# A change to a kernel

A Trainium2 kernel in raw Bass. Each change is traced through the code before it is run; then its result is given, and at the end why.

## The inputs

The reference program's inputs, by name, type and shape:

~~~text
x: float32 [32, 112, 256]
ctx_1024: float32 [32, 375, 256]
g_xattn: float32 [1]
g_ffn: float32 [1]
L0_xattn_Wq: float32 [64, 256]
L0_xattn_bq: float32 [64]
L0_xattn_Wk: float32 [64, 256]
L0_xattn_bk: float32 [64]
L0_xattn_Wv: float32 [256, 256]
L0_xattn_bv: float32 [256]
L0_ffn_Wr: float32 [256, 8]
L0_ffn_norm_w: float32 [8, 256]
L0_ffn_Wg: float32 [8, 256, 512]
L0_ffn_Wu: float32 [8, 256, 512]
L0_ffn_Wd: float32 [8, 512, 256]
L0_ffn_f_norm: float32 [256]
L0_ffn_fWg: float32 [256, 128]
L0_ffn_fWu: float32 [256, 128]
L0_ffn_fWd: float32 [128, 256]
~~~

## The kernel

This version passes the check below. Parts that the changes do not touch are left out, as marked.

~~~python
import numpy as np
import concourse.bass as bass
from concourse import mybir
from contextlib import ExitStack
F32 = mybir.dt.float32
F32R = mybir.dt.float32r
I32 = mybir.dt.int32
U32 = mybir.dt.uint32
ALU = mybir.AluOpType
ACT = mybir.ActivationFunctionType
AX = mybir.AxisListType
B, S, H, C = 32, 112, 256, 375
KC = C // 3
QK = 64
E, F, FB = 8, 512, 128
E2 = E + 2
CAP = 1024
N = B * S
G = 4
UNIT = 256
COLS = E * CAP // 128
FCOLS = 32
TABLE = COLS + FCOLS
UNITS = 48
PAY = 272
W_FB, W_INV, W_NONE = H + E, H + E + 1, H + E + 2
DUMMY = UNIT
LN_EPS, RMS_EPS = 1e-5, 1e-6
class Chain:
    def __init__(self, engine, sem):
        self.engine, self.sem, self.n = engine, sem, 0
    def put(self, ins):
        ins.then_inc(self.sem, 1)
        self.n += 1
    def link(self, ins):
        self.put(ins)
        self.engine.wait_ge(self.sem, self.n)
    def wait(self):
        self.engine.wait_ge(self.sem, self.n)
    def restart(self):
        if self.n:
            self.engine.wait_ge(self.sem, self.n)
            self.engine.sem_clear(self.sem)
            self.n = 0
def settle(engine, sem):
    engine.sem_inc(sem, 1)
class Counts:
    def __init__(self, engine, j):
        self.engine, self.j, self.kept = engine, j, {}
# ... lines 50 to 55 left out
    def wait(self, sem, a, c):
        v = self(a, c)
        if not isinstance(v, int) or v > 0:
            self.engine.wait_ge(sem, v)
def build(nc, x, ctx_rows, g2, wqT, bq, wkT, bk, wvT, bv, wr, norms, wg, wu, wd, fwg, fwu, fwd, out):
    stack = ExitStack()
    with stack:
        def sb(name, shape, dt=F32):
            return stack.enter_context(nc.sbuf_tensor(name, shape, dt))
        def sem(name):
            return stack.enter_context(nc.semaphore(name))
        payload = nc.dram_tensor("payload", [N, PAY], F32).ap()
        ident = sb("ident", [128, 128])
        before = sb("before", [S, S])
        ones = sb("ones", [128, 128])
# ... lines 71 to 73 left out
        iota_f = sb("iota_f", [128, 128])
        rev8 = sb("rev8", [S, E])
        ids = sb("ids", [S, G])
        ids_i = sb("ids_i", [S, G], I32)
        dummy_i = sb("dummy_i", [128, 2], I32)
        dummy_f = sb("dummy_f", [128, 2])
# ... lines 80 to 82 left out
        tg = sb("tg", [128, 2])
        wq_sb = sb("wq_sb", [128, 2, QK])
        wk_sb = sb("wk_sb", [128, 2, QK])
        wv_sb = sb("wv_sb", [128, 2, H])
        wr_sb = sb("wr_sb", [128, 2, E])
        bq_sb = sb("bq_sb", [QK, 1])
        bk_sb = sb("bk_sb", [QK, 1])
        bv_sb = sb("bv_sb", [S, H])
        x_sb = sb("x_sb", [S, 4, H])
        ctx_sb = sb("ctx_sb", [KC, 4, 3, H])
        stat1 = sb("stat1", [S, 2, 6])
# ... lines 94 to 96 left out
        y_sb = sb("y_sb", [S, 2, H])
        yT = sb("yT", [128, 2, S])
        ctxT = sb("ctxT", [128, 2, C])
        kpT = sb("kpT", [QK, C])
        qpT = sb("qpT", [QK, S])
        z_sb = sb("z_sb", [KC, 2, 3, S])
        avT = sb("avT", [128, 2, S])
        xb = sb("xb", [S, 2, H])
        x1 = sb("x1", [S, 2, H])
        stat2 = sb("stat2", [S, 2, 6])
        mv2 = sb("mv2", [S, 2, 2])
# ... lines 108 to 111 left out
        zs = sb("zs", [KC, S])
# ... lines 113 to 125 left out
        carry2 = sb("carry2", [S, E2], F32R)
# ... lines 127 to 141 left out
        lc_i = sb("lc_i", [S, 2, G * 3], I32)
        lc = sb("lc", [S, 2, G * 3])
        hot_lo = sb("hot_lo", [S, G * 3, 128], F32R)
        hot_col = sb("hot_col", [S, G * 3, TABLE], F32R)
        table = sb("table", [128, TABLE])
        gidx_f = sb("gidx_f", [128, TABLE])
        gidx = sb("gidx", [128, TABLE], I32)
        empty = sb("empty", [128, TABLE])
        sidx = sb("sidx", [128, TABLE], I32)
# ... lines 151 to 182 left out
        bank = [stack.enter_context(nc.psum_tensor(f"bank{i}", [128, 512], F32)) for i in range(8)]
        ps_c0, ps_c1 = bank[0], bank[1]
        ps_q, ps_k, ps_s, ps_v, ps_o, ps_r = bank[2:8]
        r_logit = ps_r[0:S, 0:E]
        r_pos = ps_r[0:S, 32:32 + G * E].rearrange("p (g e) -> p g e", e=E)
        r_pos2 = ps_r[0:S, 64:64 + G * E2].rearrange("p (g e) -> p g e", e=E2)
        r_tab = ps_r[:, 128:128 + TABLE]
        r_tot = ps_r[:, 256:256 + E + 2]
        names = ("const_in wts_in w_aff c_gp c_dve c_tanh dve_own act_own pool_own "
                 "st1 rs1_ok y_ok yT_ps c0_ps c1_ps yT_ok c0_ok c1_ok kp_ps qp_ps kp_ok qp_ok s_ps z_ok "
                 "av_ps av_ok o_ps x1_ok st2 rs3_ok h_ok base_ok zs_ok inv_ok inv_rd hT_ps hT_ok lg_ps lg_ok "
                 "top_ok ex_ok pos_ps pos_rd cnt2_ok pos2_ps pos2_rd wd_ok hot_ok tab_ps tab_ok ext_out "
                 "tot_ps plan_ok fill_out raw_gu raw_dn gu_hi gu_split wd_hi wd_split gT_ps gT_hi gT_ok wi_ok hw_ok yo_ok yo_free "
                 "dn_ps settled").split()
        s = {n: sem(n) for n in names}
        x_in = [sem(f"x_in{i}") for i in range(4)]
# ... lines 199 to 209 left out
        LAST = B // G - 1
        N_CONST = 8
        def groups(engine, body, between=None, before_tail=None, first=0, loop=(2, 7), last=LAST + 3):
            for j in range(first, loop[0]):
                body(j)
            if between:
                between()
            with engine.Fori(loop[0], loop[1]) as j:
                body(j)
            if before_tail:
                before_tail()
            for j in range(loop[1], last):
                body(j)
        def there(j, k, off):
            return not isinstance(j, int) or 0 <= G * j + k + off < B
        def group_there(j, off):
            return not isinstance(j, int) or 0 <= j + off <= LAST
        block = stack.enter_context(nc.Block())
        @block.sync
        def _(sp):
            with nc.allow_non_contiguous_dma(reason="small constants"):
                sp.dma_start(gates[:], g2.rearrange("(o a) -> o a", o=1).to_broadcast([128, 2])).then_inc(s["const_in"], 16)
                sp.dma_start(bq_sb[:], bq.rearrange("(p o) -> p o", o=1)).then_inc(s["const_in"], 16)
                sp.dma_start(bk_sb[:], bk.rearrange("(p o) -> p o", o=1)).then_inc(s["const_in"], 16)
                sp.dma_start(bv_sb[:], bv.rearrange("(o a) -> o a", o=1).to_broadcast([S, H])).then_inc(s["const_in"], 16)
            sp.dma_start(wv_sb[:], wvT.rearrange("(k p) d -> p k d", p=128)).then_inc(s["const_in"], 16)
            def load_x(row, slot):
                sp.dma_start(x_sb[:, slot, :], x[bass.ds(row, S), :]).then_inc(x_in[slot], 16)
            def load_ctx(ctx_row, slot):
                sp.dma_start(ctx_sb[0:S, slot],
                             ctx_rows[bass.ds(ctx_row, 3 * S), :].rearrange("(p c) d -> p c d", c=3)).then_inc(ctx_in[slot], 16)
                sp.dma_start(ctx_sb[S:KC, slot],
                             ctx_rows[bass.ds(ctx_row + 3 * S, C - 3 * S), :].rearrange("(p c) d -> p c d", c=3)).then_inc(ctx_in[slot], 16)
# ... lines 243 to 264 left out
            def steps(j):
                n = Counts(sp, j)
                for k in range(4):
                    if there(j, k, 3):
                        n.wait(s["av_ps"], 4, k)
                        load_ctx(G * C * j + (k + 3) * C, (k + 3) % 4)
                        n.wait(s["x1_ok"], 4, k)
                        load_x(G * S * j + (k + 3) * S, (k + 3) % 4)
                    if there(j, k, -1):
                        row = G * S * j + (k - 1) * S
                        p = (k - 1) % 2
                        n.wait(s["h_ok"], 4, k)
                        sp.dma_start(payload[bass.ds(row, S), 0:H], h_sb[:, p, :]).then_inc(h_out[p], 16)
                        n.wait(s["base_ok"], 4, k)
                        sp.dma_start(out[bass.ds(row, S), :], base[:, p, :]).then_inc(base_out[p], 16)
                    if k == 0 and group_there(j, -2):
                        n.wait(s["wd_ok"], 1, -1)
                        with nc.allow_non_contiguous_dma(reason="64 B of weights per token"):
                            sp.dma_start(payload[bass.ds(G * S * (j - 2), G * S), H:PAY].rearrange("(g p) c -> p g c", g=G),
                                         extra[:]).then_inc(s["ext_out"], 16)
            def weights(e):
                if not isinstance(e, int) or e > 0:
                    sp.wait_ge(s["gu_split"], e)
                expert_gate_up(e)
                if not isinstance(e, int) or e > 0:
                    sp.wait_ge(s["wd_split"], e)
                expert_down(e)
# ... lines 292 to 303 left out
        def _(pool):
            own = Chain(pool, s["pool_own"])
            gp = nc.gpsimd
            own.put(gp.memset(ones[:], 1.0))
            own.put(gp.iota(iota_i[:], [[1, 128]], 0, 0))
            own.put(gp.iota(ids_i[:], [[S, G]], 1, 1))
            own.put(gp.iota(dummy_i[:], [[128, 2]], N + 1, 1))
            own.put(gp.memset(exph[:], -0.5))
            own.put(gp.memset(mi3[:], 0.0))
# ... lines 313 to 323 left out
            pool.sem_inc(s["yo_free"], 1)
            pool.sem_inc(s["dn_ps"], 1)
            pool.wait_ge(s["c_tanh"], 3)
            def steps(j):
                n = Counts(pool, j)
                for k in range(4):
                    if there(j, k, 2):
                        p = k % 2
                        n.wait(s["st1"], 4, k + 3)
                        settle(pool, s["settled"])
                        own.link(gp.tensor_scalar(arg1[:, p, :], mv1[:, p, 1:2], 1.0, LN_EPS, ALU.mult, ALU.add))
                        gp.tensor_tensor(rs1[:, p, :], arg1[:, p, :], exph[:], ALU.pow).then_inc(s["rs1_ok"], 1)
                    if there(j, k, 0):
                        n.wait(s["z_ok"], 4, k + 1)
                        n.wait(s["o_ps"], 4, k)
                        own.link(gp.tensor_tensor(zs[:], z_sb[:, k % 2, 0, :], z_sb[:, k % 2, 1, :], ALU.add))
                        gp.tensor_tensor(zs[:], zs[:], z_sb[:, k % 2, 2, :], ALU.add).then_inc(s["zs_ok"], 1)
                    if there(j, k, -1):
                        p = (k - 1) % 2
                        n.wait(s["st2"], 4, k)
                        settle(pool, s["settled"])
                        own.link(gp.tensor_scalar(arg3[:, p, 0:1], mv2[:, p, 1:2], 1.0 + RMS_EPS, RMS_EPS * LN_EPS, ALU.mult, ALU.add))
                        gp.tensor_tensor(rs3[:, p, 0:1], arg3[:, p, 0:1], exph[:], ALU.pow).then_inc(s["rs3_ok"], 1)
                        own.link(gp.tensor_scalar(arg3[:, p, 1:2], mv2[:, p, 1:2], 1.0, LN_EPS, ALU.mult, ALU.add))
                        own.link(gp.tensor_tensor(rs3[:, p, 1:2], arg3[:, p, 1:2], exph[:], ALU.pow))
                        n.wait(s["rs3_ok"], 4, k)
                        own.put(gp.tensor_tensor(rs3[:, p, 2:3], arg3[:, p, 0:1], rs3[:, p, 0:1], ALU.mult))
                        own.put(gp.tensor_tensor(ab[:, p, 2:3], mv2[:, p, 0:1], rs3[:, p, 1:2], ALU.mult))
                        own.link(gp.tensor_scalar(ab[:, p, 0:1], rs3[:, p, 1:2], tg[0:S, 1:2], 1.0, ALU.mult, ALU.add))
                        own.link(gp.tensor_scalar(ab[:, p, 1:2], ab[:, p, 2:3], tg[0:S, 1:2], -1.0, ALU.mult, ALU.mult))
                        n.wait(s["inv_rd"], 4, k - 2)
                        gp.tensor_tensor(inv_t[:, p, :], rs3[:, p, 1:2], rs3[:, p, 2:3], ALU.mult).then_inc(s["inv_ok"], 1)
                        n.wait(base_out[p], 32, 16 * ((k - 1) // 2))
                        settle(pool, s["settled"])
                        gp.tensor_scalar(base[:, p, :], x1[:, p, :], ab[:, p, 0:1], ab[:, p, 1:2], ALU.mult, ALU.add).then_inc(s["base_ok"], 1)
                own.restart()
            for t in range(2):
                pool.wait_ge(s["st1"], t + 1)
                own.link(gp.tensor_scalar(arg1[:, t, :], mv1[:, t, 1:2], 1.0, LN_EPS, ALU.mult, ALU.add))
                gp.tensor_tensor(rs1[:, t, :], arg1[:, t, :], exph[:], ALU.pow).then_inc(s["rs1_ok"], 1)
            own.restart()
            groups(pool, steps)
            pool.wait_ge(s["plan_ok"], 1)
            pool.wait_ge(s["ext_out"], 16 * (B // G))
            pool.wait_ge(s["fill_out"], 16)
            for p in range(2):
                pool.wait_ge(h_out[p], 16 * B // 2)
                pool.wait_ge(base_out[p], 16 * B // 2)
            def gather(u, col):
                own.put(gp.tensor_copy(sidx_u[:, bass.ds(u, 1), :].rearrange("p o c -> p (o c)"), sidx[:, bass.ds(col, 2)]))
                own.link(gp.tensor_copy(gidx_now[:], gidx[:, bass.ds(col, 2)]))
                for i in range(2):
                    gp.indirect_dma_start(out=hg[:, i, :], out_offset=None, in_=payload,
                                          in_offset=bass.IndirectOffsetOnAxis(ap=gidx_now[:, i:i + 1], axis=0)).then_inc(hg_in[i], 16)
# ... lines 378 to 405 left out
                pool.sem_inc(s["yo_free"], 1)
# ... lines 407 to 412 left out
        def _(act_e):
            sc = nc.scalar
            act_e.wait_ge(s["const_in"], 16 * N_CONST)
            sc.activation(tg[:], gates[:], ACT.Tanh).then_inc(s["c_tanh"], 1)
            act_e.wait_ge(s["c_tanh"], 1)
            sc.activation(wv_sb[:], wv_sb[:], ACT.Copy, scale=tg[:, 0:1]).then_inc(s["c_tanh"], 1)
            sc.activation(bv_sb[:], bv_sb[:], ACT.Copy, scale=tg[0:S, 0:1]).then_inc(s["c_tanh"], 1)
            def head(n, k, off):
                c = k + off + 1
                n.wait(s["c1_ps"], 4, c)
                sc.activation(ctxT[:, 1, :], ps_c1[:, 0:C], ACT.Copy).then_inc(s["c1_ok"], 1)
                n.wait(s["yT_ps"], 4, c)
                sc.activation(yT[:], ps_q[:, 0:2 * S].rearrange("p (k q) -> p k q", k=2), ACT.Copy).then_inc(s["yT_ok"], 1)
            def proj(n, k, off):
                c = k + off + 1
                n.wait(s["kp_ps"], 4, c)
# ... lines 429 to 431 left out
            def steps(j):
                n = Counts(act_e, j)
                for k in range(4):
                    if there(j, k, 0):
                        n.wait(s["s_ps"], 4, k + 1)
                        n.wait(s["zs_ok"], 4, k - 1)
                        sc.activation(z_sb[:, k % 2], ps_s[0:KC, 0:3 * S].rearrange("p (c q) -> p c q", c=3),
                                      ACT.Sigmoid, scale=1.0 / float(np.sqrt(QK))).then_inc(s["z_ok"], 1)
                    if there(j, k, -2):
                        n.wait(s["hT_ps"], 4, k - 1)
                        sc.activation(hT[:], ps_v[:, 2 * S:4 * S].rearrange("p (k q) -> p k q", k=2), ACT.Copy).then_inc(s["hT_ok"], 1)
                    if k == 2 and group_there(j, -1):
                        n.wait(s["top_ok"], 1, 0)
                        sc.activation(sg[:, 0, :], expo[:], ACT.Sigmoid)
                        sc.activation(sg[:, 1, :], expo[:], ACT.Sigmoid, scale=-1.0).then_inc(s["ex_ok"], 1)
                    if there(j, k, 0):
                        n.wait(s["av_ps"], 4, k + 1)
                        sc.activation(avT[:], ps_v[:, 0:2 * S].rearrange("p (k q) -> p k q", k=2), ACT.Copy).then_inc(s["av_ok"], 1)
                    if there(j, k, 1):
                        proj(n, k, 1)
                    if there(j, k, 2):
                        head(n, k, 2)
# ... lines 454 to 457 left out
            def split_gate_up(q, count):
                act_e.wait_ge(s["raw_gu"], count(48))
                for k in range(2):
                    sc.activation(wg_sb[q][:, 0, k, :], raw_g[:, k, :], ACT.Copy, scale=raw_n[:, k:k + 1])
                    last = sc.activation(wu_sb[q][:, 0, k, :], raw_u[:, k, :], ACT.Copy, scale=raw_n[:, k:k + 1])
                last.then_inc(s["gu_hi"], 1)
            def split_down(q, count):
                act_e.wait_ge(s["raw_dn"], count(16))
                sc.activation(wd_sb[q][:, 0], raw_d[:], ACT.Copy).then_inc(s["wd_hi"], 1)
# ... lines 467 to 471 left out
            def next_hT(u1):
                act_e.wait_ge(s["gT_ps"], u1)
                sc.activation(hgT[:, 0, :], bank[0][:], ACT.Copy).then_inc(s["gT_hi"], 1)
# ... lines 475 to 502 left out
        def _(dve):
            own = Chain(dve, s["dve_own"])
            v = nc.vector
            dve.sem_inc(s["yo_ok"], 1)
# ... lines 507 to 517 left out
            def stats1(n, k, off):
                slot, p = (k + off) % 4, (k + off) % 2
                n.wait(x_in[slot], 16, 16 * ((k + off) // 4 + 1))
                own.link(v.bn_stats(stat1[:, p, :], x_sb[:, slot, :]))
                v.bn_aggr(mv1[:, p, :], stat1[:, p, :]).then_inc(s["st1"], 1)
            def normal1(n, k, off):
                slot, p = (k + off) % 4, (k + off) % 2
                n.wait(s["rs1_ok"], 4, k + off + 1)
                v.tensor_scalar(y_sb[:, p, :], x_sb[:, slot, :], mv1[:, p, 0:1], rs1[:, p, :],
                                ALU.subtract, ALU.mult).then_inc(s["y_ok"], 1)
            def ctx_half(n, k, off):
                n.wait(s["c0_ps"], 4, k + off + 1)
                v.tensor_copy(ctxT[:, 0, :], ps_c0[:, 0:C]).then_inc(s["c0_ok"], 1)
            def top2():
                rev = rev8[:].unsqueeze(1).to_broadcast([S, G, E])
                own.link(v.tensor_reduce(out=m12[:, 0, :], in_=logit[:], axis=AX.X, op=ALU.max))
                src = logit
                for i in range(2):
                    mx = m12[:, i, :].unsqueeze(2).to_broadcast([S, G, E])
                    own.link(v.tensor_tensor(eq[:], src[:], mx, ALU.is_equal))
                    own.link(v.tensor_tensor(eq[:], eq[:], rev, ALU.mult))
                    own.link(v.tensor_reduce(out=mi3[:, :, i], in_=eq[:], axis=AX.X, op=ALU.max))
                    own.link(v.tensor_tensor(oh[:, :, i, :], rev, mi3[:, :, i:i + 1].to_broadcast([S, G, E]), ALU.is_equal))
                    if i == 0:
                        own.link(v.scalar_tensor_tensor(rest[:], oh[:, :, 0, :], -1e30, logit[:], ALU.mult, ALU.add))
                        own.link(v.tensor_reduce(out=m12[:, 1, :], in_=rest[:], axis=AX.X, op=ALU.max))
                        src = rest
                own.link(v.tensor_tensor(rest[:], logit[:], m12[:, 0, :].unsqueeze(2).to_broadcast([S, G, E]), ALU.subtract))
                own.put(v.tensor_tensor(expo[:].rearrange("p (g e) -> p g e", e=E), rest[:],
                                        inv_g[:].unsqueeze(2).to_broadcast([S, G, E]), ALU.mult))
                own.link(v.tensor_copy(extra[:, :, E + 1], inv_g[:]))
                v.tensor_tensor(cnt[:], oh[:, :, 0, :], oh[:, :, 1, :], ALU.add).then_inc(s["top_ok"], 1)
            def carry_on(total, counts, n_e, ok_sem, n):
                own.link(v.tensor_reduce(out=csum[:, 0:n_e], in_=counts[:].bitcast(F32).rearrange("p g e -> p e g"), axis=AX.X, op=ALU.add))
                own.link(v.tensor_tensor(total[:, 0:n_e], total[:, 0:n_e].bitcast(F32), csum[:, 0:n_e], ALU.add))
            def one_pos(n, src, psem, rsem, dst):
                n.wait(s[psem], 1, 0)
                v.tensor_tensor(pm[:], oh[:], src.unsqueeze(2).to_broadcast([S, G, 2, E]), ALU.mult).then_inc(s[rsem], 1)
                n.wait(s[rsem], 1, 0)
                own.link(v.tensor_reduce(out=dst, in_=pm[:], axis=AX.X, op=ALU.add))
# ... lines 558 to 566 left out
            def slots(n):
# ... lines 568 to 570 left out
                own.link(v.tensor_tensor(slot_i[:].rearrange("p (g c) -> p g c", c=3), cpos[:], pen[:], ALU.add))
                own.put(v.tensor_single_scalar(lc_i[:, 0, :], slot_i[:], 127, ALU.bitwise_and))
                own.link(v.tensor_single_scalar(lc_i[:, 1, :], slot_i[:], 7, ALU.logical_shift_right))
                own.link(v.tensor_copy(lc[:], lc_i[:]))
                n.wait(s["ex_ok"], 1, 0)
                own.link(v.reciprocal(ex[:], sg[:, 1, :]))
                own.link(v.tensor_tensor(ex[:], ex[:], sg[:, 0, :], ALU.mult))
# ... lines 578 to 581 left out
                own.link(v.tensor_scalar(den[:, 0, :], den[:, 1, :], tg[0:S, 1:2], None, ALU.mult))
                v.tensor_tensor(extra[:, :, 0:E], wnum[:], den[:, 0, :].unsqueeze(2).to_broadcast([S, G, E]),
                                ALU.mult).then_inc(s["wd_ok"], 1)
            def hots(n):
                for i in range(G * 3):
                    own.put(v.tensor_scalar(hot_lo[:, i, :], iota_f[0:S, :], lc[:, 0, i:i + 1], None, ALU.is_equal))
                    ins = v.tensor_scalar(hot_col[:, i, :], iota_f[0:S, 0:TABLE], lc[:, 1, i:i + 1], ids[:, i // 3:i // 3 + 1],
                                          ALU.is_equal, ALU.mult)
                    if i < G * 3 - 1:
                        own.put(ins)
                    else:
                        ins.then_inc(s["hot_ok"], 1)
                own.wait()
                n.wait(s["hot_ok"], 1, -1)
            def steps(j):
                n = Counts(dve, j)
                for k in range(4):
                    if there(j, k, 2):
                        stats1(n, k, 2)
                    if there(j, k, -1):
                        p, slot = (k - 1) % 2, (k - 1) % 4
                        n.wait(s["o_ps"], 4, k)
                        own.link(v.scalar_tensor_tensor(xb[:, p, :], bv_sb[:], ps_o[0:S, H:H + 1], x_sb[:, slot, :], ALU.mult, ALU.add))
                        n.wait(s["base_ok"], 4, k - 2)
                        v.tensor_tensor(x1[:, p, :], ps_o[0:S, 0:H], xb[:, p, :], ALU.add).then_inc(s["x1_ok"], 1)
                        n.wait(s["x1_ok"], 4, k)
                        own.link(v.bn_stats(stat2[:, p, :], x1[:, p, :]))
                        v.bn_aggr(mv2[:, p, :], stat2[:, p, :]).then_inc(s["st2"], 1)
                    if k == 1 and group_there(j, -2):
                        n.wait(s["tab_ps"], 1, -1)
                        v.tensor_tensor(table[:], table[:], r_tab, ALU.add).then_inc(s["tab_ok"], 1)
                    if k == 2 and group_there(j, -1):
                        one_pos(n, r_pos, "pos_ps", "pos_rd", pos[:])
                        overflow(n)
                    if k == 3 and group_there(j, -1):
                        n.wait(s["pos2_ps"], 1, 0)
                        own.put(v.tensor_copy(cpos[:, :, 2:3], r_pos2[:, :, E:E + 1]))
                        one_pos(n, r_pos2[:, :, 0:E], "pos2_ps", "pos2_rd", cpos[:, :, 0:2])
                    if there(j, k, 2):
                        normal1(n, k, 2)
                    if there(j, k, -1):
                        n.wait(s["rs3_ok"], 4, k)
                        n.wait(h_out[p], 32, 16 * ((k - 1) // 2))
                        v.tensor_scalar(h_sb[:, p, :], x1[:, p, :], mv2[:, p, 0:1], rs3[:, p, 0:1],
                                        ALU.subtract, ALU.mult).then_inc(s["h_ok"], 1)
                    if k == 2 and group_there(j, -1):
                        carry_on(carry, cnt, E, None, n)
                    if k == 3 and group_there(j, -1):
                        slots(n)
                        carry_on(carry2, cnt2, E2, None, n)
                    if k == 0 and group_there(j, -2):
                        hots(n)
                        own.link(v.tensor_scalar(ids[:], ids[:], float(G * S), None, ALU.add))
                    if there(j, k, -2):
                        p = k % 2
                        n.wait(s["inv_ok"], 4, k - 1)
                        v.tensor_copy(inv_g[:, (k - 2) % 4:(k - 2) % 4 + 1], inv_t[:, p, :]).then_inc(s["inv_rd"], 1)
                        n.wait(s["lg_ps"], 4, k - 1)
                        v.tensor_copy(logit[:, (k - 2) % 4, :], r_logit).then_inc(s["lg_ok"], 1)
                    if there(j, k, 2):
                        ctx_half(n, k, 2)
                    if k == 1 and group_there(j, -1):
                        n.wait(s["lg_ok"], 4, k - 1)
                        n.wait(s["inv_rd"], 4, k - 1)
                        n.wait(s["ext_out"], 16, -16)
                        top2()
                own.restart()
            n = Counts(dve, 0)
            stats1(n, -2, 2)
            stats1(n, -1, 2)
            normal1(n, -2, 2)
            normal1(n, -1, 2)
            ctx_half(n, -2, 2)
            ctx_half(n, -1, 2)
            own.restart()
            def split_gate_up(q, count):
                dve.wait_ge(s["gu_hi"], count)
                for k in range(2):
                    own.put(v.scalar_tensor_tensor(wg_sb[q][:, 1, k, :], raw_g[:, k, :], raw_n[:, k:k + 1],
                                                   wg_sb[q][:, 0, k, :].bitcast(F32), ALU.mult, ALU.subtract))
                    last = v.scalar_tensor_tensor(wu_sb[q][:, 1, k, :], raw_u[:, k, :], raw_n[:, k:k + 1],
                                                  wu_sb[q][:, 0, k, :].bitcast(F32), ALU.mult, ALU.subtract)
                    if k == 0:
                        own.put(last)
                own.wait()
                last.then_inc(s["gu_split"], 1)
            def split_down(q, count):
                dve.wait_ge(s["wd_hi"], count)
                v.tensor_tensor(wd_sb[q][:, 1], raw_d[:], wd_sb[q][:, 0].bitcast(F32), ALU.subtract).then_inc(s["wd_split"], 1)
            def split_first():
                split_gate_up(0, 1)
                split_down(0, 1)
                own.restart()
            groups(dve, steps, between=split_first)
            dve.wait_ge(s["tab_ok"], B // G)
            own.put(v.tensor_scalar(gidx[:], table[:], 1.0, -1.0, ALU.max, ALU.add))
            own.link(v.tensor_scalar(empty[:], table[:], 0.0, None, ALU.is_equal))
            own.link(v.tensor_tensor(empty[:].rearrange("p (u c) -> p u c", c=2), empty[:].rearrange("p (u c) -> p u c", c=2),
                                     dummy_f[:].unsqueeze(1).to_broadcast([128, TABLE // 2, 2]), ALU.mult))
            own.put(v.scalar_tensor_tensor(sidx[:], table[:], -1.0, empty[:], ALU.add, ALU.add))
            dve.wait_ge(s["tot_ps"], 1)
            own.link(v.tensor_scalar(tot_i[:], r_tot[:, 0:E + 1], float(UNIT - 1), None, ALU.add))
            own.link(v.tensor_single_scalar(tot_i[:], tot_i[:], 8, ALU.logical_shift_right))
# ... lines 685 to 696 left out
            dve.sem_inc(s["plan_ok"], 1)
            own.put(v.tensor_scalar(uhot[:, :, 0:1], begun[:, :, 0:1], -1.0, 1.0, ALU.mult, ALU.add))
            own.link(v.tensor_tensor(uhot[:, :, 1:E + 1], begun[:, :, 0:E], begun[:, :, 1:E + 1], ALU.subtract))
            own.restart()
            def weights_of(u, u16):
                for i in range(2):
                    dve.wait_ge(hg_in[i], u16)
                own.link(v.tensor_tensor(w9[:], hg[:, :, H:W_FB + 1], uhot[:, bass.ds(u, 1), :].to_broadcast([128, 2, E + 1]), ALU.mult))
                own.put(v.tensor_reduce(out=w_next[:], in_=w9[:], axis=AX.X, op=ALU.add))
                own.link(v.tensor_reduce(out=w_exp[:], in_=w9[:, :, 0:E], axis=AX.X, op=ALU.add))
                v.tensor_tensor(wi_next[:], w_exp[:], hg[:, :, W_INV], ALU.mult).then_inc(s["wi_ok"], 1)
            def next_hT(u1):
                dve.wait_ge(s["gT_hi"], u1)
                v.tensor_tensor(hgT[:, 1, :], bank[0][:], hgT[:, 0, :].bitcast(F32), ALU.subtract).then_inc(s["gT_ok"], 1)
# ... lines 711 to 761 left out
        def _(pe):
            t = nc.tensor
            def mm(o, l, r, first, last):
                return t.matmul(o, l, r, start=first, stop=last)
            def transposes(n, k, off):
                slot, p, c = (k + off) % 4, (k + off) % 2, k + off + 1
                n.wait(ctx_in[slot], 32, 32 * ((k + off) // 4 + 1))
                for h, bk_ in enumerate((ps_c0, ps_c1)):
                    n.wait(s[f"c{h}_ok"], 4, c - 1)
                    for i in range(3):
                        last = t.transpose(bk_[:, i * KC:(i + 1) * KC], ctx_sb[:, slot, i, h * 128:(h + 1) * 128], ident[0:KC, 0:KC])
                    last.then_inc(s[f"c{h}_ps"], 1)
                n.wait(s["y_ok"], 4, c)
                n.wait(s["qp_ok"], 4, c - 1)
                for h in range(2):
                    last = t.transpose(ps_q[:, h * S:(h + 1) * S], y_sb[:, p, h * 128:(h + 1) * 128], ident[0:S, 0:S])
                last.then_inc(s["yT_ps"], 1)
            def projections(n, k, off):
                c = k + off + 1
                n.wait(s["c0_ok"], 4, c)
                n.wait(s["c1_ok"], 4, c)
                n.wait(s["kp_ok"], 4, c - 1)
                for h in range(2):
                    last = mm(ps_k[0:QK, 0:C], wk_sb[:, h, :], ctxT[:, h, :], h == 0, h == 1)
                last.then_inc(s["kp_ps"], 1)
                n.wait(s["yT_ok"], 4, c)
                for h in range(2):
                    last = mm(ps_q[0:QK, 2 * S:3 * S], wq_sb[:, h, :], yT[:, h, :], h == 0, h == 1)
                last.then_inc(s["qp_ps"], 1)
            def ranks(n, dst, counts, total, n_e, ok, ps):
                n.wait(s[ok], 1, 0)
                mm(dst, before_r[:], counts[:], True, False)
                for i in range(G - 1):
                    mm(dst[:, i + 1:G, :], ones_r[:, 0:S], counts[:, i, :].unsqueeze(1).to_broadcast([S, G - 1 - i, n_e]), False, False)
                mm(dst, ones_r[:, 0:S], total[:, 0:n_e].unsqueeze(1).to_broadcast([S, G, n_e]), False, True).then_inc(s[ps], 1)
            def steps(j):
                n = Counts(pe, j)
                for k in range(4):
                    if there(j, k, 0):
                        n.wait(s["kp_ok"], 4, k + 1)
                        n.wait(s["qp_ok"], 4, k + 1)
# ... lines 803 to 813 left out
                    if there(j, k, -1):
                        p = (k - 1) % 2
                        n.wait(s["av_ok"], 4, k)
                        n.wait(s["x1_ok"], 4, k - 1)
                        for h in range(2):
                            mm(ps_o[0:S, 0:H], avT[:, h, :], wv_sb[:, h, :], h == 0, h == 1)
                        n.wait(s["zs_ok"], 4, k)
                        mm(ps_o[0:S, H:H + 1], zs[:], ones[0:KC, 0:1], True, True).then_inc(s["o_ps"], 1)
                    if there(j, k, 0):
                        slot = k % 4
                        n.wait(s["z_ok"], 4, k + 1)
# ... lines 825 to 829 left out
                        last.then_inc(s["av_ps"], 1)
                    if k > 0 and group_there(j, -2 if k == 1 else -1):
                        n.wait(s["lg_ok"], 4, min(k - 2, B - 4 * j) if isinstance(j, int) else k - 2)
                    if k == 1 and group_there(j, -2):
                        n.wait(s["hot_ok"], 1, -1)
                        for i in range(3 * G):
                            last = mm(r_tab, hot_lo[:, i, :], hot_col[:, i, :], i == 0, i == 3 * G - 1)
                        last.then_inc(s["tab_ps"], 1)
                    if k == 2 and group_there(j, -1):
                        ranks(n, r_pos, cnt, carry, E, "top_ok", "pos_ps")
                    if k == 3 and group_there(j, -1):
                        ranks(n, r_pos2, cnt2, carry2, E2, "cnt2_ok", "pos2_ps")
                    if there(j, k, 1):
                        projections(n, k, 1)
                    if there(j, k, -2):
                        n.wait(s["hT_ok"], 4, k - 1)
                        n.wait(s["lg_ok"], 4, k - 2)
                        if k == 1 and group_there(j, -2):
                            n.wait(s["tab_ok"], 1, -1)
                        if k == 2 and group_there(j, -1):
                            n.wait(s["pos_rd"], 1, 0)
                        if k == 3 and group_there(j, -1):
                            n.wait(s["pos2_rd"], 1, 0)
                        for h in range(2):
                            last = mm(r_logit, hT[:, h, :], wr_sb[:, h, :], h == 0, h == 1)
                        last.then_inc(s["lg_ps"], 1)
                    if there(j, k, 2):
                        transposes(n, k, 2)
            pe.wait_ge(s["c_dve"], 1)
            pe.wait_ge(s["c_tanh"], 3)
            n = Counts(pe, 0)
            transposes(n, -2, 2)
            projections(n, -1, 1)
            transposes(n, -1, 2)
            groups(pe, steps)
            pe.wait_ge(s["tab_ok"], B // G)
            mm(r_tot[:, 0:E + 1], ones[0:S, :], carry2[:, 0:E + 1].bitcast(F32), True, True).then_inc(s["tot_ps"], 1)
            pe.wait_ge(s["plan_ok"], 1)
            def next_hT(u16):
                for i in range(2):
                    pe.wait_ge(hg_in[i], u16)
                    for h in range(2):
                        last = t.transpose(bank[0][:, h * UNIT + i * 128:h * UNIT + (i + 1) * 128],
                                           hg[:, i, h * 128:(h + 1) * 128], ident[:])
                last.then_inc(s["gT_ps"], 1)
# ... lines 875 to 915 left out
def kernel(**inputs):
# ... lines 917 to 935 left out
    args = [nc.dram_tensor(k, v.shape, mybir.dt.from_np(v.dtype), kind="ExternalInput").ap() for k, v in arrays.items()]
    out = nc.dram_tensor("out", [N + DUMMY, H], F32, kind="ExternalOutput").ap()
# ... lines 938 to 941 left out
~~~

## The check

Each version is built for the chip and then run in the instruction-level simulator with its race detector on. The run must end, and the outputs must be finite and agree with the reference within bounds. A version can fail by a data race, a semaphore race, a deadlock, NaN or inf, wrong values, a read of memory that it has not written, or a refusal by the build. The simulator fills memory that was never written with NaN and refuses most reads of bytes that still belong to an earlier tile.

## Change 1, to the kernel above

~~~diff
--- before.py
+++ after.py
@@ -87,7 +87,7 @@
         wr_sb = sb("wr_sb", [128, 2, E])
         bq_sb = sb("bq_sb", [QK, 1])
         bk_sb = sb("bk_sb", [QK, 1])
-        bv_sb = sb("bv_sb", [S, H])
+        bv_sb = sb("bv_sb", [KC, H])
         x_sb = sb("x_sb", [S, 4, H])
         ctx_sb = sb("ctx_sb", [KC, 4, 3, H])
         stat1 = sb("stat1", [S, 2, 6])
@@ -101,7 +101,6 @@
         qpT = sb("qpT", [QK, S])
         z_sb = sb("z_sb", [KC, 2, 3, S])
         avT = sb("avT", [128, 2, S])
-        xb = sb("xb", [S, 2, H])
         x1 = sb("x1", [S, 2, H])
         stat2 = sb("stat2", [S, 2, 6])
         mv2 = sb("mv2", [S, 2, 2])
@@ -187,12 +186,12 @@
         r_pos = ps_r[0:S, 32:32 + G * E].rearrange("p (g e) -> p g e", e=E)
         r_pos2 = ps_r[0:S, 64:64 + G * E2].rearrange("p (g e) -> p g e", e=E2)
         r_tab = ps_r[:, 128:128 + TABLE]
-        r_tot = ps_r[:, 256:256 + E + 2]
+        r_tot = ps_s[:, 0:E + 2]
         names = ("const_in wts_in w_aff c_gp c_dve c_tanh dve_own act_own pool_own "
                  "st1 rs1_ok y_ok yT_ps c0_ps c1_ps yT_ok c0_ok c1_ok kp_ps qp_ps kp_ok qp_ok s_ps z_ok "
                  "av_ps av_ok o_ps x1_ok st2 rs3_ok h_ok base_ok zs_ok inv_ok inv_rd hT_ps hT_ok lg_ps lg_ok "
-                 "top_ok ex_ok pos_ps pos_rd cnt2_ok pos2_ps pos2_rd wd_ok hot_ok tab_ps tab_ok ext_out "
-                 "tot_ps plan_ok fill_out raw_gu raw_dn gu_hi gu_split wd_hi wd_split gT_ps gT_hi gT_ok wi_ok hw_ok yo_ok yo_free "
+                 "top_ok ex_ok pos_ps pos_rd cnt2_ok pos2_ps pos2_rd wd_ok lc_ok hlo_ok hot_ok carried tab_ps tab_ok ext_out "
+                 "tot_ps plan_ok rows_ok fill_out raw_gu raw_dn gu_hi gu_split wd_hi wd_split gT_ps gT_hi gT_ok wi_ok hw_ok yo_ok yo_free "
                  "dn_ps settled").split()
         s = {n: sem(n) for n in names}
         x_in = [sem(f"x_in{i}") for i in range(4)]
@@ -231,7 +230,7 @@
                 sp.dma_start(gates[:], g2.rearrange("(o a) -> o a", o=1).to_broadcast([128, 2])).then_inc(s["const_in"], 16)
                 sp.dma_start(bq_sb[:], bq.rearrange("(p o) -> p o", o=1)).then_inc(s["const_in"], 16)
                 sp.dma_start(bk_sb[:], bk.rearrange("(p o) -> p o", o=1)).then_inc(s["const_in"], 16)
-                sp.dma_start(bv_sb[:], bv.rearrange("(o a) -> o a", o=1).to_broadcast([S, H])).then_inc(s["const_in"], 16)
+                sp.dma_start(bv_sb[:], bv.rearrange("(o a) -> o a", o=1).to_broadcast([KC, H])).then_inc(s["const_in"], 16)
             sp.dma_start(wv_sb[:], wvT.rearrange("(k p) d -> p k d", p=128)).then_inc(s["const_in"], 16)
             def load_x(row, slot):
                 sp.dma_start(x_sb[:, slot, :], x[bass.ds(row, S), :]).then_inc(x_in[slot], 16)
@@ -306,7 +305,7 @@
             gp = nc.gpsimd
             own.put(gp.memset(ones[:], 1.0))
             own.put(gp.iota(iota_i[:], [[1, 128]], 0, 0))
-            own.put(gp.iota(ids_i[:], [[S, G]], 1, 1))
+            own.put(gp.iota(ids_i[:], [[S, G]], 1 - G * S, 1))
             own.put(gp.iota(dummy_i[:], [[128, 2]], N + 1, 1))
             own.put(gp.memset(exph[:], -0.5))
             own.put(gp.memset(mi3[:], 0.0))
@@ -324,6 +323,13 @@
             pool.sem_inc(s["yo_free"], 1)
             pool.sem_inc(s["dn_ps"], 1)
             pool.wait_ge(s["c_tanh"], 3)
+            def hot_rows(n, half):
+                n.wait(s["lc_ok"], 1, -1)
+                part = 3 * G // 2
+                settle(pool, s["settled"])
+                for i in range(half * part, (half + 1) * part):
+                    last = gp.tensor_scalar(hot_lo[:, i, :], iota_f[0:S, :], lc[:, 0, i:i + 1], None, ALU.is_equal)
+                last.then_inc(s["hlo_ok"], 1)
             def steps(j):
                 n = Counts(pool, j)
                 for k in range(4):
@@ -338,6 +344,8 @@
                         n.wait(s["o_ps"], 4, k)
                         own.link(gp.tensor_tensor(zs[:], z_sb[:, k % 2, 0, :], z_sb[:, k % 2, 1, :], ALU.add))
                         gp.tensor_tensor(zs[:], zs[:], z_sb[:, k % 2, 2, :], ALU.add).then_inc(s["zs_ok"], 1)
+                    if k == 0 and group_there(j, -2) and not there(j, k, -1):
+                        hot_rows(n, 0)
                     if there(j, k, -1):
                         p = (k - 1) % 2
                         n.wait(s["st2"], 4, k)
@@ -356,6 +364,10 @@
                         n.wait(base_out[p], 32, 16 * ((k - 1) // 2))
                         settle(pool, s["settled"])
                         gp.tensor_scalar(base[:, p, :], x1[:, p, :], ab[:, p, 0:1], ab[:, p, 1:2], ALU.mult, ALU.add).then_inc(s["base_ok"], 1)
+                        if k == 0 and group_there(j, -2):
+                            hot_rows(n, 0)
+                    if k == 0 and group_there(j, -2):
+                        hot_rows(n, 1)
                 own.restart()
             for t in range(2):
                 pool.wait_ge(s["st1"], t + 1)
@@ -369,6 +381,7 @@
             for p in range(2):
                 pool.wait_ge(h_out[p], 16 * B // 2)
                 pool.wait_ge(base_out[p], 16 * B // 2)
+            pool.wait_ge(s["rows_ok"], 1)
             def gather(u, col):
                 own.put(gp.tensor_copy(sidx_u[:, bass.ds(u, 1), :].rearrange("p o c -> p (o c)"), sidx[:, bass.ds(col, 2)]))
                 own.link(gp.tensor_copy(gidx_now[:], gidx[:, bass.ds(col, 2)]))
@@ -416,9 +429,11 @@
             sc.activation(tg[:], gates[:], ACT.Tanh).then_inc(s["c_tanh"], 1)
             act_e.wait_ge(s["c_tanh"], 1)
             sc.activation(wv_sb[:], wv_sb[:], ACT.Copy, scale=tg[:, 0:1]).then_inc(s["c_tanh"], 1)
-            sc.activation(bv_sb[:], bv_sb[:], ACT.Copy, scale=tg[0:S, 0:1]).then_inc(s["c_tanh"], 1)
+            sc.activation(bv_sb[:], bv_sb[:], ACT.Copy, scale=tg[0:KC, 0:1]).then_inc(s["c_tanh"], 1)
             def head(n, k, off):
                 c = k + off + 1
+                n.wait(s["c0_ps"], 4, c)
+                sc.activation(ctxT[:, 0, :], ps_c0[:, 0:C], ACT.Copy).then_inc(s["c0_ok"], 1)
                 n.wait(s["c1_ps"], 4, c)
                 sc.activation(ctxT[:, 1, :], ps_c1[:, 0:C], ACT.Copy).then_inc(s["c1_ok"], 1)
                 n.wait(s["yT_ps"], 4, c)
@@ -525,9 +540,6 @@
                 n.wait(s["rs1_ok"], 4, k + off + 1)
                 v.tensor_scalar(y_sb[:, p, :], x_sb[:, slot, :], mv1[:, p, 0:1], rs1[:, p, :],
                                 ALU.subtract, ALU.mult).then_inc(s["y_ok"], 1)
-            def ctx_half(n, k, off):
-                n.wait(s["c0_ps"], 4, k + off + 1)
-                v.tensor_copy(ctxT[:, 0, :], ps_c0[:, 0:C]).then_inc(s["c0_ok"], 1)
             def top2():
                 rev = rev8[:].unsqueeze(1).to_broadcast([S, G, E])
                 own.link(v.tensor_reduce(out=m12[:, 0, :], in_=logit[:], axis=AX.X, op=ALU.max))
@@ -571,7 +583,8 @@
                 own.link(v.tensor_tensor(slot_i[:].rearrange("p (g c) -> p g c", c=3), cpos[:], pen[:], ALU.add))
                 own.put(v.tensor_single_scalar(lc_i[:, 0, :], slot_i[:], 127, ALU.bitwise_and))
                 own.link(v.tensor_single_scalar(lc_i[:, 1, :], slot_i[:], 7, ALU.logical_shift_right))
-                own.link(v.tensor_copy(lc[:], lc_i[:]))
+                v.tensor_copy(lc[:], lc_i[:]).then_inc(s["lc_ok"], 1)
+            def weights(n):
                 n.wait(s["ex_ok"], 1, 0)
                 own.link(v.reciprocal(ex[:], sg[:, 1, :]))
                 own.link(v.tensor_tensor(ex[:], ex[:], sg[:, 0, :], ALU.mult))
@@ -582,34 +595,39 @@
                 own.link(v.tensor_scalar(den[:, 0, :], den[:, 1, :], tg[0:S, 1:2], None, ALU.mult))
                 v.tensor_tensor(extra[:, :, 0:E], wnum[:], den[:, 0, :].unsqueeze(2).to_broadcast([S, G, E]),
                                 ALU.mult).then_inc(s["wd_ok"], 1)
-            def hots(n):
-                for i in range(G * 3):
-                    own.put(v.tensor_scalar(hot_lo[:, i, :], iota_f[0:S, :], lc[:, 0, i:i + 1], None, ALU.is_equal))
+            def hots(n, part):
+                for i in part:
                     ins = v.tensor_scalar(hot_col[:, i, :], iota_f[0:S, 0:TABLE], lc[:, 1, i:i + 1], ids[:, i // 3:i // 3 + 1],
                                           ALU.is_equal, ALU.mult)
                     if i < G * 3 - 1:
                         own.put(ins)
                     else:
                         ins.then_inc(s["hot_ok"], 1)
-                own.wait()
-                n.wait(s["hot_ok"], 1, -1)
+            def add_table(n):
+                n.wait(s["tab_ps"], 1, -1)
+                v.tensor_tensor(table[:], table[:], r_tab, ALU.add).then_inc(s["tab_ok"], 1)
+            def next_ids(n):
+                own.link(v.tensor_scalar(ids[:], ids[:], float(G * S), None, ALU.add))
             def steps(j):
                 n = Counts(dve, j)
+                tail = isinstance(j, int) and j > LAST
                 for k in range(4):
                     if there(j, k, 2):
                         stats1(n, k, 2)
                     if there(j, k, -1):
                         p, slot = (k - 1) % 2, (k - 1) % 4
                         n.wait(s["o_ps"], 4, k)
-                        own.link(v.scalar_tensor_tensor(xb[:, p, :], bv_sb[:], ps_o[0:S, H:H + 1], x_sb[:, slot, :], ALU.mult, ALU.add))
                         n.wait(s["base_ok"], 4, k - 2)
-                        v.tensor_tensor(x1[:, p, :], ps_o[0:S, 0:H], xb[:, p, :], ALU.add).then_inc(s["x1_ok"], 1)
+                        v.tensor_tensor(x1[:, p, :], ps_o[0:S, 0:H], x_sb[:, slot, :], ALU.add).then_inc(s["x1_ok"], 1)
                         n.wait(s["x1_ok"], 4, k)
                         own.link(v.bn_stats(stat2[:, p, :], x1[:, p, :]))
                         v.bn_aggr(mv2[:, p, :], stat2[:, p, :]).then_inc(s["st2"], 1)
-                    if k == 1 and group_there(j, -2):
-                        n.wait(s["tab_ps"], 1, -1)
-                        v.tensor_tensor(table[:], table[:], r_tab, ALU.add).then_inc(s["tab_ok"], 1)
+                        if k == 0 and tail:
+                            n.wait(s["lc_ok"], 1, -1)
+                            next_ids(n)
+                            hots(n, range(0, 4))
+                    if k == 1 and group_there(j, -2) and not tail:
+                        add_table(n)
                     if k == 2 and group_there(j, -1):
                         one_pos(n, r_pos, "pos_ps", "pos_rd", pos[:])
                         overflow(n)
@@ -629,30 +647,37 @@
                     if k == 3 and group_there(j, -1):
                         slots(n)
                         carry_on(carry2, cnt2, E2, None, n)
-                    if k == 0 and group_there(j, -2):
-                        hots(n)
-                        own.link(v.tensor_scalar(ids[:], ids[:], float(G * S), None, ALU.add))
+                        if tail:
+                            dve.sem_inc(s["carried"], 1)
+                            dve.wait_ge(s["lc_ok"], B // G)
+                            next_ids(n)
+                            hots(n, range(3 * G))
+                        weights(n)
+                    if k == 0 and group_there(j, -2) and not tail:
+                        n.wait(s["lc_ok"], 1, -1)
+                        next_ids(n)
+                        hots(n, range(3 * G))
                     if there(j, k, -2):
                         p = k % 2
                         n.wait(s["inv_ok"], 4, k - 1)
                         v.tensor_copy(inv_g[:, (k - 2) % 4:(k - 2) % 4 + 1], inv_t[:, p, :]).then_inc(s["inv_rd"], 1)
                         n.wait(s["lg_ps"], 4, k - 1)
                         v.tensor_copy(logit[:, (k - 2) % 4, :], r_logit).then_inc(s["lg_ok"], 1)
-                    if there(j, k, 2):
-                        ctx_half(n, k, 2)
+                        if k == 0 and tail:
+                            hots(n, range(4, 3 * G))
                     if k == 1 and group_there(j, -1):
                         n.wait(s["lg_ok"], 4, k - 1)
                         n.wait(s["inv_rd"], 4, k - 1)
                         n.wait(s["ext_out"], 16, -16)
                         top2()
+                        if tail:
+                            add_table(n)
                 own.restart()
             n = Counts(dve, 0)
             stats1(n, -2, 2)
             stats1(n, -1, 2)
             normal1(n, -2, 2)
             normal1(n, -1, 2)
-            ctx_half(n, -2, 2)
-            ctx_half(n, -1, 2)
             own.restart()
             def split_gate_up(q, count):
                 dve.wait_ge(s["gu_hi"], count)
@@ -672,13 +697,7 @@
                 split_gate_up(0, 1)
                 split_down(0, 1)
                 own.restart()
-            groups(dve, steps, between=split_first)
-            dve.wait_ge(s["tab_ok"], B // G)
-            own.put(v.tensor_scalar(gidx[:], table[:], 1.0, -1.0, ALU.max, ALU.add))
-            own.link(v.tensor_scalar(empty[:], table[:], 0.0, None, ALU.is_equal))
-            own.link(v.tensor_tensor(empty[:].rearrange("p (u c) -> p u c", c=2), empty[:].rearrange("p (u c) -> p u c", c=2),
-                                     dummy_f[:].unsqueeze(1).to_broadcast([128, TABLE // 2, 2]), ALU.mult))
-            own.put(v.scalar_tensor_tensor(sidx[:], table[:], -1.0, empty[:], ALU.add, ALU.add))
+            groups(dve, steps, between=split_first, last=LAST + 2)
             dve.wait_ge(s["tot_ps"], 1)
             own.link(v.tensor_scalar(tot_i[:], r_tot[:, 0:E + 1], float(UNIT - 1), None, ALU.add))
             own.link(v.tensor_single_scalar(tot_i[:], tot_i[:], 8, ALU.logical_shift_right))
@@ -697,7 +716,15 @@
             dve.sem_inc(s["plan_ok"], 1)
             own.put(v.tensor_scalar(uhot[:, :, 0:1], begun[:, :, 0:1], -1.0, 1.0, ALU.mult, ALU.add))
             own.link(v.tensor_tensor(uhot[:, :, 1:E + 1], begun[:, :, 0:E], begun[:, :, 1:E + 1], ALU.subtract))
+            add_table(Counts(dve, LAST + 2))
+            dve.wait_ge(s["tab_ok"], B // G)
+            own.put(v.tensor_scalar(gidx[:], table[:], 1.0, -1.0, ALU.max, ALU.add))
+            own.link(v.tensor_scalar(empty[:], table[:], 0.0, None, ALU.is_equal))
+            own.link(v.tensor_tensor(empty[:].rearrange("p (u c) -> p u c", c=2), empty[:].rearrange("p (u c) -> p u c", c=2),
+                                     dummy_f[:].unsqueeze(1).to_broadcast([128, TABLE // 2, 2]), ALU.mult))
+            own.put(v.scalar_tensor_tensor(sidx[:], table[:], -1.0, empty[:], ALU.add, ALU.add))
             own.restart()
+            dve.sem_inc(s["rows_ok"], 1)
             def weights_of(u, u16):
                 for i in range(2):
                     dve.wait_ge(hg_in[i], u16)
@@ -794,8 +821,15 @@
                 for i in range(G - 1):
                     mm(dst[:, i + 1:G, :], ones_r[:, 0:S], counts[:, i, :].unsqueeze(1).to_broadcast([S, G - 1 - i, n_e]), False, False)
                 mm(dst, ones_r[:, 0:S], total[:, 0:n_e].unsqueeze(1).to_broadcast([S, G, n_e]), False, True).then_inc(s[ps], 1)
+            def table_part(n):
+                n.wait(s["hot_ok"], 1, -1)
+                n.wait(s["hlo_ok"], 2, -2)
+                for i in range(3 * G):
+                    last = mm(r_tab, hot_lo[:, i, :], hot_col[:, i, :], i == 0, i == 3 * G - 1)
+                last.then_inc(s["tab_ps"], 1)
             def steps(j):
                 n = Counts(pe, j)
+                tail = isinstance(j, int) and j == LAST + 1
                 for k in range(4):
                     if there(j, k, 0):
                         n.wait(s["kp_ok"], 4, k + 1)
@@ -816,9 +850,9 @@
                         n.wait(s["av_ok"], 4, k)
                         n.wait(s["x1_ok"], 4, k - 1)
                         for h in range(2):
-                            mm(ps_o[0:S, 0:H], avT[:, h, :], wv_sb[:, h, :], h == 0, h == 1)
+                            mm(ps_o[0:S, 0:H], avT[:, h, :], wv_sb[:, h, :], h == 0, False)
                         n.wait(s["zs_ok"], 4, k)
-                        mm(ps_o[0:S, H:H + 1], zs[:], ones[0:KC, 0:1], True, True).then_inc(s["o_ps"], 1)
+                        mm(ps_o[0:S, 0:H], zs[:], bv_sb[:], False, True).then_inc(s["o_ps"], 1)
                     if there(j, k, 0):
                         slot = k % 4
                         n.wait(s["z_ok"], 4, k + 1)
@@ -830,21 +864,21 @@
                         last.then_inc(s["av_ps"], 1)
                     if k > 0 and group_there(j, -2 if k == 1 else -1):
                         n.wait(s["lg_ok"], 4, min(k - 2, B - 4 * j) if isinstance(j, int) else k - 2)
-                    if k == 1 and group_there(j, -2):
-                        n.wait(s["hot_ok"], 1, -1)
-                        for i in range(3 * G):
-                            last = mm(r_tab, hot_lo[:, i, :], hot_col[:, i, :], i == 0, i == 3 * G - 1)
-                        last.then_inc(s["tab_ps"], 1)
+                    if k == 1 and group_there(j, -2) and not tail:
+                        table_part(n)
                     if k == 2 and group_there(j, -1):
                         ranks(n, r_pos, cnt, carry, E, "top_ok", "pos_ps")
                     if k == 3 and group_there(j, -1):
                         ranks(n, r_pos2, cnt2, carry2, E2, "cnt2_ok", "pos2_ps")
+                        if tail:
+                            pe.wait_ge(s["carried"], 1)
+                            mm(r_tot[:, 0:E + 1], ones[0:S, :], carry2[:, 0:E + 1].bitcast(F32), True, True).then_inc(s["tot_ps"], 1)
                     if there(j, k, 1):
                         projections(n, k, 1)
                     if there(j, k, -2):
                         n.wait(s["hT_ok"], 4, k - 1)
                         n.wait(s["lg_ok"], 4, k - 2)
-                        if k == 1 and group_there(j, -2):
+                        if k == 1 and group_there(j, -2) and not tail:
                             n.wait(s["tab_ok"], 1, -1)
                         if k == 2 and group_there(j, -1):
                             n.wait(s["pos_rd"], 1, 0)
@@ -853,6 +887,10 @@
                         for h in range(2):
                             last = mm(r_logit, hT[:, h, :], wr_sb[:, h, :], h == 0, h == 1)
                         last.then_inc(s["lg_ps"], 1)
+                    if tail and k == 1:
+                        pe.wait_ge(s["lg_ok"], B)
+                        table_part(n)
+                        pe.wait_ge(s["tab_ok"], LAST)
                     if there(j, k, 2):
                         transposes(n, k, 2)
             pe.wait_ge(s["c_dve"], 1)
@@ -862,8 +900,6 @@
             projections(n, -1, 1)
             transposes(n, -1, 2)
             groups(pe, steps)
-            pe.wait_ge(s["tab_ok"], B // G)
-            mm(r_tot[:, 0:E + 1], ones[0:S, :], carry2[:, 0:E + 1].bitcast(F32), True, True).then_inc(s["tot_ps"], 1)
             pe.wait_ge(s["plan_ok"], 1)
             def next_hT(u16):
                 for i in range(2):
~~~

### Trace

1. Hunks in diff order.
 - `bv_sb` grows to [KC=125, H], in its allocation and its broadcast DMA.
 - `xb` is deleted.
 - `r_tot` moves from `ps_r` to `ps_s`.
 - Semaphores `lc_ok`, `hlo_ok`, `carried` and `rows_ok` are new.
 - `ids_i` starts at 1 - G*S.
 - Pool gains `hot_rows`, which writes `hot_lo` in two halves, and a `rows_ok` wait before the gathers.
 - ACT scales `bv_sb` by `tg[0:KC]`. `head` now copies `ps_c0` to `ctxT[:, 0, :]` and raises `c0_ok`.
 - DVE loses `ctx_half`, in its definition, steady calls and two prologue calls.
 - DVE splits `slots` from `weights`, builds only `hot_col` in `hots`, moves `next_ids` first, simplifies `x1`, and ends at j=8 with a tail.
 - DVE finishes the table after `plan_ok`.
 - PE gets `table_part`, bias by matmul, and `r_tot` at j=8, k=3.

2. Bias matmul. `mm(ps_o[0:S, 0:H], zs[:], bv_sb[:], False, True)` has K=125, M=112, N=256, all fp32, inside one bank. It adds (sum of zs over 125 rows) * bv[h], the same product as the removed `xb` line. The first avT matmul has start True on the same columns, so their has_written bits are set and the third matmul accumulates. `tg` has 128 rows, so `tg[0:KC]` is legal. PE reads `bv_sb` after `pe.wait_ge(s["c_tanh"], 3)`, and the third `c_tanh` increment is the scaling of `bv_sb`. Closed.

3. `x1` now reads `ps_o` and `x_sb` directly. `n.wait(s["o_ps"], 4, k)` precedes it. The next write of `ps_o` waits for `x1_ok` on PE, and `load_x` also waits for `x1_ok`. The earlier reader of `x1[:, p]` on DVE, the `h_sb` instruction two tokens back, is followed by an `own.link` on `bn_stats` one token later. Pool's read is covered by `base_ok`. Closed.

4. `hot_lo` on Pool. At step j the group is j-2. `lc_ok` reaches j-1 in step j-1, k=3, and `n.wait(s["lc_ok"], 1, -1)` asks j-1: j=2 asks 1, j=5 asks 4, j=9 asks 8. Old rows of `hot_lo` were read by the PE table product of group j-3. DVE waited for its `tab_ps` in `add_table` before `slots` raised `lc_ok`, so the overwrite is ordered. `hlo_ok` gains two per group, and PE asks 2j-2: 2 at j=2, 14 at j=8, 16 at j=9. At j=9, `there(9, 0, -1)` is 35 < 32, false, so the separate branch calls half 0. With a loop register `there` returns True and only the inner call is made. Does the last increment cover the five rows before it? Each Q7 core takes its instructions in order, and the Trainium skill (GPSIMD Engine Reference) gates completion on all eight cores, so the last completion covers them.

5. `lc` overwrite by `slots` at k=3. Pool and DVE readers are covered by `tab_ps`, because PE issued that product only after `hot_ok` and `hlo_ok`. In the tail `add_table` stands at j=8, k=1, still before `slots`. Closed.

6. `ids`. The start is 1-448, and the first `next_ids` adds 448 before the first `hots`, giving 1. The last `hots` instruction raises only `hot_ok`, but the next `next_ids` follows a `tab_ps` wait that depends on it. Closed.

7. Tail. At j=8, `hots` writes entries 0..3 and then 4..11, so `hot_ok`=7. PE at k=1 waits for `lg_ok`=32, asks `hot_ok` 7 and `hlo_ok` 14, raises `tab_ps` to 7 and waits for `tab_ok` 7. DVE reaches `add_table` after `top2`, whose waits are `lg_ok` 32, `inv_rd` 32 and `ext_out` 112. The last needs `wd_ok` 7 from j=7. No cycle. At k=3 `carried` follows the linked `carry_on`, and PE then writes `r_tot` in `ps_s`, whose sigmoid reads ended long before. At j=9 PE asks `hot_ok` 8, raised at j=8, k=3. `Counts(dve, LAST + 2)` asks `tab_ps` 8. Pool waits for `rows_ok` before using `gidx` and `sidx`. Closed on the printed lines.

8. `ctxT[:, 0, :]` on ACT. The copy waits for `c0_ps` at c, raised by PE after projections c-1, so the old content has been read. PE waits for `c0_ok` before projecting c and before refilling `ps_c0`. The ACT prologue is left out, but `head` is already what supplies `c1_ok` and `yT_ok` there. Closed for `ctxT`.

9. Waits that left DVE with `ctx_half`. The removed line was `n.wait(s["c0_ps"], 4, k + off + 1)`. Did it guard anything beyond `ps_c0`? `normal1` writes `y_sb[:, p, :]` with p = token % 2 and waits only for `rs1_ok`. PE reads that slot in `transposes`, between `n.wait(s["y_ok"], 4, c)` and the increment of `yT_ps`; DVE waits for `yT_ps` nowhere in the printed steps. In the old code, prologue `ctx_half(n, -1, 2)` waited for `c0_ps` >= 2. PE raises that with token 1's context transposes, issued after token 0's `y_sb` transposes. The Trainium skill (TensorE: Matmul & The Clock Gate) says matmuls complete in program order, so that wait protected `y_sb` slot 0.

10. New first trip. The DVE prologue runs `normal1` for tokens 0 and 1, then `own.restart()`. At j=0, k=0 it runs `stats1(n, 0, 2)`: `x_in[2]` >= 16 and an `own.link`. `there(0, 0, -1)` is false, so there is no `o_ps` wait. Then `normal1(n, 0, 2)` waits for `rs1_ok` >= 3 and writes `y_sb[:, 0, :]` with token 2. Does Pool order this through PE? Its token 2 branch waits for `st1` >= 3 only, computes `arg1` and `rs1`, and raises `rs1_ok`. `split_first` runs only after j=1. No PE increment stands in the chain.

11. PE at that time runs `transposes(n, -2, 2)` after `c_dve`, `c_tanh` >= 3, `ctx_in[0]` >= 32, `y_ok` >= 1. Token 0's transposes read `y_sb[:, 0, :]`, and nothing printed makes them finish before DVE's third `normal1`. The SP prologue is left out; it supplies `x_in[2]`, and no printed line makes that load depend on PE.

12. Later trips. At k=1 DVE waits for `o_ps` >= 1. PE raises it in step 1, after `transposes` of token 2 in step 0, so token 1's slot is free when token 3 overwrites it. In a middle trip, token 4j+k has been transposed two steps before `o_ps` 4j+k is raised. Only the first trip is open, and one unordered pair suffices.

13. Weighing. The new table path, the counts and the tail close. The removed `c0_ps` wait leaves DVE's write of token 2 into `y_sb[:, 0, :]` unordered with PE's read of token 0 in the same bytes. The printed waits leave it open on every schedule, and it is met near the start, before any output exists. Actual overlap could also spoil values, but the race detector should report the pair first. The forecast is a data race on `y_sb`; the remaining doubt is an unseen SP wait.

Verdict before the run: it fails with a data race (chance of passing: 10 in 100).

### Result

The version failed with a data race.

~~~text
RaceCondition: Single-core race (core 0)
WRITE(y_sb) without proper synchronization with prior op READ(y_sb) which is PE instruction #7, but this WRITE is only synchronized with PE instructions through #0.
Prior Instruction I-2926 :  PE Matmult wait:S[y_ok]>=1 out=[dt.float32@bank2_set:[[512, 128], [1, 112]]] in=[dt.float32@ident_set:[[128, 112], [1, 112]], dt.float32@y_sb_set:[[512, 112], [1, 128]]] start_tensor_calc=True stop_tensor_calc=True is_transpose=True tile_size=(128, 128) tile_position=(0, 0) 
Current Instruction I-1762 : DVE TensorScalarPtr wait:S[rs1_ok]>=3 out=[dt.float32@y_sb_set:[[512, 112], [1, 256]]] in=[dt.float32@x_sb_set+512:[[1024, 112], [1, 256]], dt.float32@mv1_set:[[4, 112], [1, 1]], dt.float32@rs1_set:[[2, 112], [1, 1]]] op0=AluOpType.subtract reverse0=False op1=AluOpType.mult reverse1=False apply_transpose=False is_tensor_scalar_addr=False is_scalar_tensor_tensor=False is_tensor_tensor_scan=False negate_second_output=False  update:S[y_ok]++1
~~~

## Trying a fix

Steps 9 to 11 found this. PE instruction #7, I-2926, is token 0's `y_sb` transpose with `y_ok` >= 1; I-1762 is token 2's `normal1` with `rs1_ok` >= 3. A repair must make `normal1` wait for the slot's previous `yT_ps`, count `k + off - 1`.

~~~diff
--- before.py
+++ after.py
@@ -539,4 +539,5 @@
                 slot, p = (k + off) % 4, (k + off) % 2
                 n.wait(s["rs1_ok"], 4, k + off + 1)
+                n.wait(s["yT_ps"], 4, k + off - 1)
                 v.tensor_scalar(y_sb[:, p, :], x_sb[:, slot, :], mv1[:, p, 0:1], rs1[:, p, :],
                                 ALU.subtract, ALU.mult).then_inc(s["y_ok"], 1)
~~~

Token 2 now asks `yT_ps` 1 and token 3 asks 2, which token 0's and token 1's last transposes raise. The two prologue calls ask -1 and 0 and emit no wait. In step k, PE needs only earlier DVE work to reach the count, so no cycle appears. The copy of `ctxT[:, 0, :]` stays on ACT. What remains is a second fault in the reworked tail or in left-out lines; the printed counts there close, so a pass is likely. Chance of passing: 86 in 100.

The patched version passed the check.

The run confirms that the `yT_ps` wait closes the race and that no other fault stops this version in the simulator; it was not run on a chip. The patch cures the fault. From token 3 on, the earlier `o_ps` wait already orders the pair, so there the new wait adds no order. The "must" of the try was too strict: a wait for a later PE increment can order the pair too, as the wait for `c0_ps` >= 2 did before the change. The try's argument against a cycle rested also on left-out lines, those of `Counts` and those that raise `qp_ok`; the passing run met no deadlock. No part of the change is given up.

## Why change 1 failed

The rule comes from the message and the code: a write to a reused slot must be ordered after the slot's last read on every engine. Before the change, that order for token 2 came only as a by-product of the prologue's `ctx_half(n, -1, 2)`. The Trainium skill's architecture page calls unsynchronised access to shared memory a real hazard, so a chip could feed token 2 into token 0's attention.

The trace in hindsight. The forecast before the run was right. Step 9 decided it, by asking what the removed `c0_ps` wait guarded besides `ps_c0`. Step 10 held, and step 12 correctly confined the gap to token 2. Step 8 rested on the left-out ACT prologue and step 11 on the left-out SP prologue; the message settles step 11's doubt, since it puts the write's synchronisation with PE only through #0. The patched version keeps the same table, tail and bias changes and passes, which supports steps 2 to 8 in the simulator only.

To carry over. When a wait leaves an engine, list every buffer whose reuse it ordered there, including double-buffered slots that the instruction behind the wait never touched, and trace each kind of reuse of those slots, the first after the prologue included.
